# A change to a kernel

A Trainium2 kernel in raw Bass. Each change is traced through the code before it is run; then its result is given, and at the end why.

## The inputs

From the reference program:

~~~python
kernel_name = 'mk_vit_tower_d1_tok_img1024_r4_7b8331'
~~~

The reference program's inputs, by name, type and shape:

~~~text
x: float32 [8, 512, 256, 4]
L0_tok_weight: float32 [256, 4]
L0_tok_weighted_sum: float32 [256, 256]
L0_attn_qkv_w: float32 [768, 256]
L0_attn_qkv_b: float32 [768]
L0_attn_out_w: float32 [256, 256]
L0_attn_out_b: float32 [256]
L0_ffn_Wg: float32 [256, 8]
L0_ffn_bg: float32 [8]
L0_ffn_W1: float32 [8, 256, 1024]
L0_ffn_b1: float32 [8, 1024]
L0_ffn_W2: float32 [8, 1024, 256]
L0_ffn_b2: float32 [8, 256]
~~~

## The kernel

This version passes the check below. Parts that the changes do not touch are left out, as marked.

~~~python
from contextlib import ExitStack
import concourse.bass as bass
from concourse import mybir
F32 = mybir.dt.float32
F32R = mybir.dt.float32r
F16 = mybir.dt.float16
I32 = mybir.dt.int32
ALU = mybir.AluOpType
ACT = mybir.ActivationFunctionType
AX = mybir.AxisListType
P = 128
BATCHES = 8
TOKENS = 512
TT = TOKENS // P
D = 256
DK = D // P
TAPS = 4
XK = D * TAPS // P
HEADS = 16
HD = D // HEADS
GROUPS = HEADS // 4
QKV = 3 * D
EXPERTS = 8
HIDDEN = 1024
HM = HIDDEN // P
CHUNKS = EXPERTS * HM
LAG = 3
HBUFS = 4
UNITS = GROUPS * TT
LN_EPS = 1e-5
NORM_EPS = 1e-12
SCORE_SCALE = HD ** -0.5
ONE_BITS = 127 << 23
EXPONENT = 0x7F800000
RSQRT_GUESS = 0x5F3759DF
TOP = 2.0 ** 14
FLOOR = 2.0 ** -40
def attention_order(alone=False, sooner=0.0):
    steps = []
    for t in range(TT):
        steps += [(MIX[t - 1] - 0.05 if t else 0.3, "split", t), (MIX[t], "mix", t),
                  (9.0 - sooner + 1.5 * t, "ln1_turn", t), (10.55 - sooner + 1.5 * t, "qkv", t),
                  (10.6 - sooner + 1.5 * t, "rotate", t),
                  (UNIT[max(t - 1, 0)] + 0.1 * min(t, 1), "unit", t), (UNIT[t] + 0.3, "stack", t)]
    steps += [(6.8, "ln1", 0), (15.7 - sooner, "qk_norm", 0), (24.0, "out_bias", 0)]
    if alone:
        early = ["mix_weights 0", "split_half 0", "mix_weights 1", "split_half 1", "split 1", "split 2", "mix 0",
                 "split 3", "mix 1", "projections 0", "ln1_half 0", "mix 2", "mix 3", "ln1_turn 0", "ln1_turn 1",
                 "ln1_half 1", "qkv 0", "rotate 0", "ln1_turn 2", "qkv 1", "rotate 1", "ln1_turn 3", "qkv 2",
                 "rotate 2", "qkv 3", "rotate 3", "qk_norm 0", "unit 0", "unit 1", "stack 0", "unit 2", "stack 1",
                 "unit 3", "stack 2", "stack 3", "projections 1"]
        steps = [(0.1 * k, name.split()[0], int(name.split()[1])) for k, name in enumerate(early)]
        steps.append((30.0, "out_bias", 0))
    first = 25.6
    for n in range(2 * UNITS):
        steps.append((first + PACE * n, "scores", n))
    for u in range(UNITS):
        steps.append((first + PACE * min(2 * u + 3, 2 * UNITS) + 1e-6, "weigh", u))
    for g in range(GROUPS):
        steps += [(first + PACE * (8 * (g + 1) + 1) + 0.15, "out_copy", g),
                  (first + PACE * (8 * (g + 1) + 3) + 0.2, "out_turn", g)]
    tail = first + PACE * (2 * UNITS + 4) + 1
    for t in range(TT):
        steps += [(tail + t, "att_turn", t), (tail + t + 1.1, "project", t), (tail + 7.6 + 0.8 * t, "ln2_turn", t),
                  (tail + 8.5 + 0.8 * t, "logits", t)]
    steps += [(tail + 5.2, "ln2", 0), (tail + 11.2, "gates", 0), (tail + 12.7, "gates_turn", 0),
              (tail + 13.7, "bias2", 0)]
    steps.sort(key=lambda s: s[0])
    return steps
PACE = 0.66
MIX = [2.1, 3.5, 4.9, 6.3]
UNIT = [18.55, 19.4, 20.2, 21.0]
PIECES = 4
# ... lines 74 to 112 left out
def exps_first(order):
    order = list(order)
    for k in range(len(order) - 1):
        if order[k][0] == "f1" and order[k + 1][0] in ("scores", "gates"):
            order[k], order[k + 1] = order[k + 1], order[k]
    return order
class Signal:
    def __init__(self, sem, per_batch):
        self.sem, self.per_batch = sem, per_batch
    def at(self, batch, count):
        return batch * self.per_batch + count
def wait(eng, signal, batch, count):
    value = signal.at(batch, count)
    if not (isinstance(value, int) and value <= 0):
        eng.wait_ge(signal.sem, value)
class Chain:
    def __init__(self, sem):
        self.sem, self.count = sem, 0
    def link(self, eng, ins):
        ins.then_inc(self.sem, 1)
        self.count += 1
        eng.wait_ge(self.sem, self.count)
def build(nc, x_t, mix_w, mix_sum_t, qkv_w_t, qkv_b, out_w_t, out_b, gate_w, gate_b, w1, b1_t, w2, b2,
          rope_cos, rope_sin, unit, out):
    first_order, second_order, merged, last_order = bodies()
    w1_parts = nc.dram_tensor("w1_parts", [EXPERTS, P, 2, DK, HIDDEN], F16, kind="Internal").ap()
    maxima_rows = nc.dram_tensor("maxima_rows", [EXPERTS - 2, P, 3], F32, kind="Internal").ap()
    w2_parts = nc.dram_tensor("w2_parts", [EXPERTS, P, 2, HM, D], F16, kind="Internal").ap()
    with ExitStack() as ctx:
        def sb(name, shape, dt=F32):
            return ctx.enter_context(nc.sbuf_tensor(name, shape, dt))
        def bank(name):
            return ctx.enter_context(nc.psum_tensor(name, [P, 512], F32))
        def two_banks(name):
            return ctx.enter_context(nc.psum_tensor(name, [P, 2, 512], F32))
        def sem(name):
            return ctx.enter_context(nc.semaphore(name))
        def signal(name, per_batch):
            return Signal(sem(name), per_batch)
        ident = sb("ident", [P, P])
        mix = sb("mix", [P, 2, XK, D], F32R)
        qkvw = sb("qkvw", [P, 2, DK, QKV], F32R)
        outw = sb("outw", [P, 2, DK, D], F32R)
        qkvb = sb("qkvb", [P, QKV])
# ... lines 157 to 164 left out
        cos = sb("cos", [P, TT, HD])
        sin = sb("sin", [P, TT, HD])
# ... lines 167 to 171 left out
        resid = sb("resid", [P, TT, D])
# ... lines 173 to 175 left out
        qk = sb("qk", [P, TT, 2 * D])
        tmp_a = sb("tmp_a", [P, 2 * D])
        tmp_b = sb("tmp_b", [P, 2 * D])
# ... lines 179 to 181 left out
        v1 = sb("v1", [P, TT, HEADS, 2, HD])
# ... lines 183 to 194 left out
        stats = sb("stats", [P, TT, 2, 3])
# ... lines 196 to 225 left out
        bank_s = [both_s[:, i, :] for i in range(2)]
# ... lines 227 to 232 left out
        tile_ps = [b[:, 0:DK * P].rearrange("p (k t) -> p k t", t=P) for b in (bank_m, bank_o)]
        consts_in = sem("consts_in")
        pool_consts = sem("pool_consts")
        b2_in = sem("b2_in")
        b2_made = Chain(sem("b2_made"))
        mix_in = [sem(f"mix_in{i}") for i in range(2)]
        proj_in = [sem(f"proj_in{i}") for i in range(2)]
        mix_made = [sem(f"mix_made{i}") for i in range(2)]
        set_hi = sem("set_hi")
        set_lo = sem("set_lo")
# ... lines 243 to 256 left out
        x_hi = signal("x_hi", 2 * TT)
        x_lo = signal("x_lo", 2 * TT)
        x_used = signal("x_used", 2 * TT)
        mixed_out = signal("mixed_out", 2 * TT)
        ln1_out = signal("ln1_out", TT)
        ln1_turned = signal("ln1_turned", TT)
        ln1_hi = signal("ln1_hi", TT)
        ln1_lo = signal("ln1_lo", TT)
        resid_biased = signal("resid_biased", 1)
        qkv_done = signal("qkv_done", TT)
        qkv_out = signal("qkv_out", 2 * TT)
        squared = signal("squared", TT)
        cosined = signal("cosined", TT)
        summed = signal("summed", TT)
# ... lines 271 to 296 left out
        att_v = Chain(sem("att_v"))
# ... lines 298 to 306 left out
        def x_rows(b, t):
            return spare_w1[:, t - 2] if b == 0 and t >= 2 else xraw[t % 2]
        def x_parts(b, t, half):
            return odd_x[half] if b == 0 and t % 2 else (xh[:, half_x[half]], xl[:, half_x[half]])
        def x_landed(eng, b, t):
            if b == 0 and t >= 2:
                eng.wait_ge(x_first[t - 2], 16)
            else:
                wait(eng, x_in[t % 2], b, 16 * (t // 2 + 1) - (16 if b else 0))
        def x_free(eng, b, t, half):
            back = 2 if b == 0 else 1
            if t >= back or b:
                wait(eng, x_used, b, 2 * (t - back) + half + 1)
        def score_banks(n, alone):
            return both_h if alone and n % 2 else both_s
        def qkv_banks(t, alone):
            return bank_h if alone and t % 2 else bank_s
        def stack_slots(t, a):
            stack_t = stacks[t % 2]
            high, low = ((stack_t[:, 0, :, 0:4:2, :], stack_t[:, 0, :, 1:4:2, :]) if a == 0 else
                         (stack_t[:, 1, :, 0:2, :], stack_t[:, 1, :, 2:4, :]))
            values = units_at[:, t % 2, a * D:(a + 1) * D].rearrange("p (h d) -> p h d", d=HD)
            return high, low, values.unsqueeze(2).broadcast_to([P, HEADS, 2, HD])
        def piece(p, part):
            half, quarter = divmod(p % PIECES, PIECES // 2)
            w = (w2s if half else w1s)[p // PIECES % 2]
            cut = slice(1024 * quarter, 1024 * (quarter + 1))
            return (w[:, part].rearrange("p k n -> p (k n)")[:, cut],
                    raw[:, 2048 * half:2048 * (half + 1)][:, cut], scl[:, half:half + 1])
        def run(eng, steps):
            def ordered(steps_):
                return exps_first(steps_) if eng is nc.scalar else steps_
            for stage, n in ordered(first_order):
                steps(stage, n, 0 if stage == "f1" else None, 0)
            for stage, n in ordered(second_order):
                steps(stage, n, 0, 1)
            for i in range(1, BATCHES - 1):
                for stage, n in ordered(merged):
                    steps(stage, n, i, i + 1)
            for stage, n in last_order:
                steps(stage, n, BATCHES - 1, None)
# ... lines 348 to 350 left out
        raw_qkv = spare_w2[:, 0:DK * QKV]
        raw_out = spare_w2[:, DK * QKV:DK * (QKV + D)]
        made = probs[0][:].rearrange("p j t -> p (j t)")
        half_x = [slice(XK // 2 * i, XK // 2 * (i + 1)) for i in range(2)]
        half_mix = [slice(XK // 2 * D * i, XK // 2 * D * (i + 1)) for i in range(2)]
        flat_mix = [mix[:, part].rearrange("p k o -> p (k o)") for part in range(2)]
        def make_mix(eng, half):
            rows = made.rearrange("p (k o) -> p k o", o=D)
            eng.wait_ge(mix_in[0], 32)
            if half:
                eng.wait_ge(mix_in[1], 16)
            for k in range(XK)[half_x[half]]:
                ins = eng.tensor_tensor(rows[:, k, :], sums[:, k % DK, :], taps[:, k // DK, :], ALU.mult)
            ins.then_inc(mix_made[half], 1)
        @block.sync
        def _(sp):
            def load_x(b, tiles):
                for t in tiles:
                    if b:
                        wait(sp, x_lo, b, 2 * (t - 1))
                        wait(sp, x_hi, b, 2 * (t - 1))
                    sp.dma_start(x_rows(b, t)[:], x_t[b * TT + t])\
                        .then_inc(x_first[t - 2] if b == 0 and t >= 2 else x_in[t % 2].sem, 16)
            sp.dma_start(sums, mix_sum_t.rearrange("(k p) o -> p k o", p=P)).then_inc(mix_in[0], 16)
            sp.dma_start(taps[:, 0:TAPS // 2], mix_w[0:TAPS // 2].partition_broadcast(P)).then_inc(mix_in[0], 16)
            load_x(0, [0])
            sp.dma_start(taps[:, TAPS // 2:TAPS], mix_w[TAPS // 2:TAPS].partition_broadcast(P))\
              .then_inc(mix_in[1], 16)
            load_x(0, [1, 2, 3])
            sp.dma_start(raw_qkv.rearrange("p (k n) -> p k n", k=DK),
                         qkv_w_t.rearrange("(k p) n -> p k n", p=P)).then_inc(proj_in[0], 16)
            sp.dma_start(raw_out.rearrange("p (k n) -> p k n", k=DK),
                         out_w_t.rearrange("(k p) n -> p k n", p=P)).then_inc(proj_in[1], 16)
            for dst, src in ((ident, unit), (qkvb, qkv_b.partition_broadcast(P)), (cos, rope_cos), (sin, rope_sin),
                             (outb, out_b.partition_broadcast(P)), (gatew, gate_w.rearrange("(k p) e -> p k e", p=P)),
                             (gateb, gate_b.partition_broadcast(P)), (b1raw, b1_t)):
                sp.dma_start(dst[:], src).then_inc(consts_in, 16)
            for part in range(3):
                sp.dma_start(b2raw[part * EXPERTS:(part + 1) * EXPERTS], b2).then_inc(b2_in, 16)
            def load_raw_w1(e):
                if e:
                    sp.wait_ge(parts_lo, PIECES * (e - 1) + PIECES // 2)
                else:
                    sp.wait_ge(set_lo, 2)
                sp.dma_start(raw[:, 0:2048].rearrange("p (k n) -> p k n", k=DK),
                             w1[e].rearrange("(k p) n -> p k n", p=P)).then_inc(raw_in[0], 16)
            def load_raw_w2(e):
                if e:
                    sp.wait_ge(parts_lo, PIECES * e)
                sp.dma_start(raw[:, 2048:4096].rearrange("p (k n) -> p k n", k=HM),
                             w2[e].rearrange("(k p) n -> p k n", p=P)).then_inc(raw_in[1], 16)
            def share_maxima(e):
                sp.wait_ge(maxima, 3 * (e + 1))
                sp.dma_start(maxima_rows[e - 2], mx[:]).then_inc(maxima_out, 16)
                sp.wait_ge(maxima_out, 16 * (e - 1))
                sp.wait_ge(scales, e)
                wait(sp, b2_done, 1, 0)
                sp.dma_start(mxs, maxima_rows[e - 2].partition_broadcast(P)).then_inc(maxima_in, 16)
            def load_raw(e):
                load_raw_w1(e)
                load_raw_w2(e)
            def store_parts(e):
                sp.wait_ge(parts_hi, PIECES * (e + 1))
                sp.wait_ge(parts_lo, PIECES * (e + 1))
                sp.dma_start(w1_parts[e], w1s[e % 2][:]).then_inc(parts_out[e % 2], 16)
                sp.dma_start(w2_parts[e], w2s[e % 2][:]).then_inc(parts_out[e % 2], 16)
            def load_expert(b, e):
                s = e % 2
                wait(sp, z_ready, b, HM * (e - 1))
                sp.dma_start(w1s[s][:], w1_parts[e]).then_inc(w1_in[s].sem, 16)
                wait(sp, f2_done, b, HM * (e - 1))
                sp.dma_start(w2s[s][:], w2_parts[e]).then_inc(w2_in[s].sem, 16)
            def turn_stacks(b, tiles):
                for t in tiles:
                    for a in range(2):
                        wait(sp, stack_ready, b, 2 * t + a + 1)
                        if t == 0:
                            wait(sp, scored, b, 0)
                        else:
                            wait(sp, stack_turned[a], b, 16 * t)
                        sp.dma_start_transpose((qt, kt)[a][:, :, t * P:(t + 1) * P],
                                               stacks[t % 2][:, a].rearrange("p h s d -> p (h s d)"))\
                          .then_inc(stack_turned[a].sem, 16)
            def store(b):
                for half in range(2):
                    tiles = slice(TT // 2 * half, TT // 2 * (half + 1))
                    wait(sp, acc_done, b, EXPERTS * TT - TT // 2 * (1 - half))
                    sp.dma_start(out[b].rearrange("(t p) d -> p t d", p=P)[:, tiles], accs[b % 2][:, tiles])\
                      .then_inc(stored.sem, 16)
# ... lines 440 to 482 left out
        def _(pool):
            def steps(stage, n, fb, ab):
                if stage == "f1":
                    wait(pool, h_hi, fb, 2 * (n + 1))
                    wait(pool, f2_done, fb, n - HBUFS + 1)
                    pool.tensor_tensor(hl[n % HBUFS][:], h32[n % 2][:], hh[n % HBUFS][:], ALU.subtract)\
                        .then_inc(h_lo.sem, 1)
                elif stage == "rotate":
                    wait(pool, qkv_out, ab, 2 * n + 1)
                    wait(pool, summed, ab, n)
                    wait(pool, b2_done, ab, 0)
                    pool.tensor_tensor(tmp_a[:].rearrange("p (h d) -> p h d", d=HD),
                                       qk[:, n, :].rearrange("p (h d) -> p h d", d=HD),
                                       cos[:, n, :].unsqueeze(1).broadcast_to([P, 2 * HEADS, HD]), ALU.mult)\
                        .then_inc(cosined.sem, 1)
                elif stage == "reduce":
                    pool.wait_ge(maxima, 3 * (n + 1))
                    if n:
                        pool.wait_ge(scales, n)
                    pool.partition_all_reduce(mxr[:], mx[:], P, bass.bass_isa.ReduceOp.max).then_inc(maxima_all, 1)
                elif stage == "out_bias":
                    wait(pool, ln1_out, ab, TT)
                    if fb is None:
                        wait(pool, scored, ab, 2)
                    pool.tensor_tensor(resid[:], resid[:], outb[:].unsqueeze(1).broadcast_to([P, TT, D]),
                                       ALU.add).then_inc(resid_biased.sem, 1)
            pool.memset(v1[:, :, :, 1, :], 1.0).then_inc(pool_consts, 1)
            pool.wait_ge(consts_in, 16 * 8)
            run(pool, steps)
        @block.scalar
        def _(act):
            def copy(out_ap, in_ap):
                return act.activation(out_ap, in_ap, ACT.Copy)
            def split_x(b, t, halves):
                x_landed(act, b, t)
                for half in halves:
                    x_free(act, b, t, half)
                    copy(x_parts(b, t, half)[0], x_rows(b, t)[:, half_x[half]]).then_inc(x_hi.sem, 1)
            def steps(stage, n, fb, ab):
                if stage == "split":
# ... lines 523 to 525 left out
                elif stage == "mix_weights":
                    act.wait_ge(mix_made[n], 1)
                    copy(flat_mix[0][:, half_mix[n]], made[:, half_mix[n]]).then_inc(set_hi, 1)
                elif stage == "projections":
                    w, cut = ((qkvw, raw_qkv), (outw, raw_out))[n]
                    act.wait_ge(proj_in[n], 16)
                    copy(w[:, 0].rearrange("p k n -> p (k n)"), cut).then_inc(set_hi, 1)
                elif stage == "ln1_turn":
                    wait(act, ln1_turned, ab, n + 1)
                    if n >= 2:
                        wait(act, qkv_done, ab, n - 1)
                    wait(act, projected, ab, 0)
                    copy(turned_h[:, n % 2], tile_ps[n % 2]).then_inc(ln1_hi.sem, 1)
                elif stage == "rotate":
                    wait(act, qkv_out, ab, 2 * n + 1)
                    wait(act, weighed, ab, 0)
                    act.activation(squares[n], qk[:, n, :], ACT.Square).then_inc(squared.sem, 1)
                elif stage == "stack":
                    wait(act, qk_unit, ab, n + 1)
                    for a in range(2):
# ... lines 546 to 548 left out
                        high, _, unit_qk = stack_slots(n, a)
                        copy(high, unit_qk).then_inc(stack_hi.sem, 1)
                elif stage == "scores":
                    u, half = divmod(n, 2)
# ... lines 553 to 603 left out
        def _(pe):
            def parts(out_ap, high, low, w, lo_w, start=True, stop=True):
                n = len(high)
                for k in range(n):
                    pe.matmul(out_ap, high[k], w[k], start=start and k == 0, stop=False, skip_group_check=True)
                    pe.matmul(out_ap, high[k], lo_w[k], start=False, stop=False, skip_group_check=True)
                    last = pe.matmul(out_ap, low[k], w[k], start=False, stop=stop and k == n - 1,
                                     skip_group_check=True)
                return last
            def turn(signal_, t, source):
                for k in range(DK):
                    last = pe.transpose(tile_ps[t % 2][:, k, :], source(k), ident[:])
                last.then_inc(signal_.sem, 1)
            def steps(stage, n, fb, ab):
                if stage == "mix":
                    wait(pe, mixed_out, ab, 2 * (n - 1))
                    if n < 2:
                        wait(pe, accn_ready, ab, 0)
                    for half in range(2):
                        if n == 0 and fb is None:
                            pe.wait_ge(set_lo, half + 1)
                        wait(pe, x_hi, ab, 2 * n + half + 1)
                        wait(pe, x_lo, ab, 2 * n + half + 1)
                        ks = range(XK)[half_x[half]]
                        high, low = x_parts(ab, n, half)
                        last = parts(bank_s[n % 2][:, 0:D], [high[:, k % (XK // 2), :] for k in ks], [low[:, k % (XK // 2), :] for k in ks],
                                     [mix[:, 0, k, :] for k in ks], [mix[:, 1, k, :] for k in ks],
                                     start=half == 0, stop=half == 1)
                        last.then_inc(x_used.sem, 1)
                elif stage == "ln1_turn":
                    wait(pe, ln1_out, ab, n + 1)
# ... lines 635 to 638 left out
                    else:
                        wait(pe, gt_out, ab, 0)
                    if n == 0 and fb is None:
                        pe.wait_ge(consts_in, 16 * 8)
                    turn(ln1_turned, n, lambda k: normed[:, n, k * P:(k + 1) * P])
                elif stage == "qkv":
                    wait(pe, ln1_hi, ab, n + 1)
                    wait(pe, ln1_lo, ab, n + 1)
                    wait(pe, mixed_out, ab, 2 * TT)
                    if fb is None and n >= 2:
                        wait(pe, qkv_out, ab, 2 * (n - 1))
                    elif fb is not None:
                        wait(pe, qkv_out, ab, 2 * n)
                    at_qk, at_v = qkv_banks(n, fb is None)
                    if n == 0 and fb is None:
                        pe.wait_ge(set_lo, 3)
                    high = [turned_h[:, n % 2, k, :] for k in range(DK)]
                    low = [turned_l[:, n % 2, k, :] for k in range(DK)]
                    parts(at_qk[:, :], high, low, [qkvw[:, 0, k, 0:2 * D] for k in range(DK)],
                          [qkvw[:, 1, k, 0:2 * D] for k in range(DK)])
                    last = parts(at_v[:, 0:D], high, low, [qkvw[:, 0, k, 2 * D:QKV] for k in range(DK)],
                                 [qkvw[:, 1, k, 2 * D:QKV] for k in range(DK)])
                    last.then_inc(qkv_done.sem, 1)
                elif stage == "scores":
                    (g, tile), half = divmod(n // 2, TT), n % 2
                    if n == 0:
                        for turned in stack_turned:
                            wait(pe, turned, ab, 16 * TT)
                        wait(pe, qkv_out, ab, 2 * TT)
                    wait(pe, exped, ab, n - (1 if fb is None else 0))
                    for j in range(2):
                        h = 4 * g + 2 * half + j
                        lo = 64 * j
                        pe.matmul(score_banks(n, fb is None)[:, j, :], kt[lo:lo + 64, h // 2, tile * P:(tile + 1) * P],
                                  qt[lo:lo + 64, h // 2, :], start=True, stop=True).then_inc(scored.sem, 1)
                elif stage == "weigh":
                    g, tile = divmod(n, TT)
                    wait(pe, exped, ab, 2 * (n + 1))
                    if n == 0:
                        wait(pe, qkv_out, ab, 2 * TT)
                        wait(pe, ln1_lo, ab, TT)
                        if fb is None:
                            pe.wait_ge(pool_consts, 1)
                    if tile == 0:
                        wait(pe, o_out, ab, g)
                    for j in range(4):
# ... lines 685 to 704 left out
                elif stage == "project":
                    wait(pe, att_hi, ab, n + 1)
                    wait(pe, att_lo, ab, n + 1)
                    wait(pe, exped, ab, 2 * UNITS)
                    wait(pe, h2_out, ab, n - 1)
                    if n == 0 and fb is None:
                        pe.wait_ge(set_lo, 4)
                    last = parts(bank_s[n % 2][:, 0:D], [turned_h[:, n % 2, k, :] for k in range(DK)],
                                 [turned_l[:, n % 2, k, :] for k in range(DK)], [outw[:, 0, k, :] for k in range(DK)],
                                 [outw[:, 1, k, :] for k in range(DK)])
# ... lines 715 to 783 left out
        def _(dve):
            def rsqrt(v, cut):
                a, b, c = y1[:, cut], y2[:, cut], y3[:, cut]
                att_v.link(dve, dve.tensor_scalar(b.bitcast(I32), v.bitcast(I32), 1, None,
                                                  ALU.logical_shift_right))
                att_v.link(dve, dve.tensor_scalar(a.bitcast(I32), b.bitcast(I32), -1.0, float(RSQRT_GUESS),
                                                  ALU.mult, ALU.add))
                for _ in range(3):
                    att_v.link(dve, dve.scalar_tensor_tensor(b, a, -0.5, a, ALU.mult, ALU.mult))
                    att_v.link(dve, dve.tensor_tensor(c, b, v, ALU.mult))
                    att_v.link(dve, dve.scalar_tensor_tensor(a, c, 1.5, a, ALU.add, ALU.mult))
            def norm_scale(tiles):
                st, g, m, v = stats[:, tiles], gap[:, tiles], mean[:, tiles], var[:, tiles]
                dve.tensor_tensor(g, st[:, :, 0, 1], st[:, :, 1, 1], ALU.subtract)
                dve.tensor_tensor(m, st[:, :, 0, 1], st[:, :, 1, 1], ALU.add)
                att_v.link(dve, dve.tensor_tensor(v, st[:, :, 0, 2], st[:, :, 1, 2], ALU.add))
                dve.tensor_scalar(m, m, 0.5, None, ALU.mult)
                dve.tensor_scalar(v, v, 1.0 / D, LN_EPS, ALU.mult, ALU.add)
                att_v.link(dve, dve.scalar_tensor_tensor(g, g, 0.25, g, ALU.mult, ALU.mult))
                att_v.link(dve, dve.tensor_tensor(v, v, g, ALU.add))
                rsqrt(v, tiles)
            def split_x(b, t, halves):
                x_landed(dve, b, t)
                for half in halves:
                    high, low = x_parts(b, t, half)
                    wait(dve, x_hi, b, 2 * t + half + 1)
                    x_free(dve, b, t, half)
                    dve.tensor_tensor(low, x_rows(b, t)[:, half_x[half]], high.bitcast(F32), ALU.subtract)\
                        .then_inc(x_lo.sem, 1)
            def steps(stage, n, fb, ab):
# ... lines 814 to 817 left out
                elif stage == "mix_weights":
                    if n == 0:
                        make_mix(dve, 0)
                        make_mix(dve, 1)
                    dve.wait_ge(set_hi, n + 1)
                    dve.wait_ge(mix_made[n], 1)
                    dve.tensor_tensor(flat_mix[1][:, half_mix[n]], made[:, half_mix[n]],
                                      flat_mix[0][:, half_mix[n]].bitcast(F32), ALU.subtract).then_inc(set_lo, 1)
                elif stage == "projections":
                    w, cut = ((qkvw, raw_qkv), (outw, raw_out))[n]
                    high, low = (w[:, part].rearrange("p k n -> p (k n)") for part in range(2))
                    dve.wait_ge(set_hi, 3 + n)
                    dve.tensor_tensor(low, cut, high.bitcast(F32), ALU.subtract).then_inc(set_lo, 1)
                elif stage == "mix":
                    wait(dve, x_used, ab, 2 * (n + 1))
                    dve.tensor_copy(resid[:, n, :], bank_s[n % 2][:, 0:D]).then_inc(mixed_out.sem, 1)
                    dve.bn_stats(stats[:, n].rearrange("p h s -> p (h s)"), bank_s[n % 2][:, 0:D])\
                       .then_inc(mixed_out.sem, 1)
                elif stage == "ln1":
                    wait(dve, mixed_out, ab, 2 * TT)
                    norm_scale(slice(0, TT))
                    wait(dve, ln2_turned, ab, 0)
                    for t in range(TT):
                        dve.tensor_scalar(normed[:, t, :], resid[:, t, :], mean[:, t:t + 1], y1[:, t:t + 1],
                                          ALU.subtract, ALU.mult).then_inc(ln1_out.sem, 1)
                elif stage == "ln1_half":
                    wait(dve, mixed_out, ab, TT * (n + 1))
                    norm_scale(slice(TT // 2 * n, TT // 2 * (n + 1)))
                    for t in range(TT // 2 * n, TT // 2 * (n + 1)):
                        dve.tensor_scalar(normed[:, t, :], resid[:, t, :], mean[:, t:t + 1], y1[:, t:t + 1],
                                          ALU.subtract, ALU.mult).then_inc(ln1_out.sem, 1)
                elif stage == "ln1_turn":
                    if n == 0 and fb is None:
                        dve.wait_ge(consts_in, 16 * 8)
                    wait(dve, ln1_hi, ab, n + 1)
                    if n >= 2:
                        wait(dve, qkv_done, ab, n - 1)
                    dve.tensor_tensor(turned_l[:, n % 2], tile_ps[n % 2], turned_h[:, n % 2].bitcast(F32),
                                      ALU.subtract)\
                       .then_inc(ln1_lo.sem, 1)
                elif stage == "qkv":
                    wait(dve, qkv_done, ab, n + 1)
                    if n == 0:
                        wait(dve, weighed, ab, 0)
                    at_qk, at_v = qkv_banks(n, fb is None)
                    dve.tensor_tensor(qk[:, n, :], at_qk[:, :], qkvb[:, 0:2 * D], ALU.add).then_inc(qkv_out.sem, 1)
                    dve.tensor_tensor(v1[:, n, :, 0, :], at_v[:, 0:D].rearrange("p (h d) -> p h d", d=HD),
                                      qkvb[:, 2 * D:QKV].rearrange("p (h d) -> p h d", d=HD), ALU.add)\
                       .then_inc(qkv_out.sem, 1)
                elif stage == "rotate":
                    row = qk[:, n, :]
                    wait(dve, qkv_out, ab, 2 * n + 1)
                    pairs = row.rearrange("p (h f two) -> p h f two", f=HD // 2, two=2)
                    swapped = tmp_b[:].rearrange("p (h f two) -> p h f two", f=HD // 2, two=2)
                    sines = sin[:, n, :].rearrange("p (f two) -> p f two", two=2)
                    for side in range(2):
                        s = sines[:, :, side].unsqueeze(1).broadcast_to([P, 2 * HEADS, HD // 2])
                        ins = dve.tensor_tensor(swapped[:, :, :, side], pairs[:, :, :, 1 - side], s, ALU.mult)
                    att_v.link(dve, ins)
                    wait(dve, cosined, ab, n + 1)
                    wait(dve, squared, ab, n + 1)
# ... lines 879 to 998 left out
                elif stage == "parts":
                    high, _, _ = piece(n, 0)
                    low, cut, scale = piece(n, 1)
                    if n < 2 * PIECES:
                        dve.tensor_scalar(high, cut, scale, None, ALU.mult).then_inc(parts_hi, 1)
                    dve.wait_ge(parts_hi, n + 1)
                    dve.scalar_tensor_tensor(low, cut, scale, high, ALU.mult, ALU.subtract).then_inc(parts_lo, 1)
            def stack_b2():
                dve.wait_ge(b2_in, 16 * 3)
                dve.wait_ge(consts_in, 16 * 8)
                b2_made.link(dve, dve.tensor_copy(b2sb[:], b2raw[:]))
                dve.tensor_reduce(b2low[:], ident[0:3 * EXPERTS, 2 * EXPERTS:3 * EXPERTS], AX.X, ALU.add)
                b2_made.link(dve, dve.scalar_tensor_tensor(b2raw[:], b2sb[:].bitcast(F32), -2.0, b2raw[:],
                                                           ALU.mult, ALU.add))
                b2_made.link(dve, dve.scalar_tensor_tensor(b2sb[:], b2raw[:], b2low[:], b2sb[:].bitcast(F32),
                                                           ALU.mult, ALU.add))
# ... lines 1015 to 1035 left out
_OUTS = [((8, 512, 256), "float32")]
def _rope_tables(np):
    pos = np.arange(TOKENS, dtype=np.float32)
    half = HD // 2
    inv = (np.float32(1.0) / np.power(np.float32(2500), np.arange(half, dtype=np.float32) / np.float32(half)))
    theta = (pos[:, None] * inv.astype(np.float32)[None, :]).astype(np.float32)
    s, c = np.sin(theta), np.cos(theta)
    cos = np.repeat(c, 2, axis=1)
    sin = np.stack([-s, s], axis=-1).reshape(TOKENS, HD)
    return [np.ascontiguousarray(a.reshape(TT, P, HD).transpose(1, 0, 2)).astype(np.float32) for a in (cos, sin)]
def kernel(**inputs):
# ... lines 1047 to 1052 left out
    cos, sin = _rope_tables(_np)
# ... lines 1054 to 1073 left out
    for name, a in laid.items():
        a = _np.ascontiguousarray(a)
        arrays[f"in_{name}_dram"] = a
        args.append(nc.dram_tensor(f"in_{name}_dram", a.shape, _mybir.dt.from_np(a.dtype), kind="ExternalInput").ap())
    for n, (shape, dtype) in enumerate(_OUTS):
        dt = _mybir.dt.from_np(_np.dtype(dtype))
        args.append(nc.dram_tensor(f"out_{n}_dram", shape, dt, kind="ExternalOutput").ap())
# ... lines 1081 to 1085 left out
~~~

## The check

Each version is built for the chip and then run in the instruction-level simulator with its race detector on. The run must end, and the outputs must be finite and agree with the reference within bounds. A version can fail by a data race, a semaphore race, a deadlock, NaN or inf, wrong values, a read of memory that it has not written, or a refusal by the build. The simulator fills memory that was never written with NaN and refuses most reads of bytes that still belong to an earlier tile.

## Change 1, to the kernel above

~~~diff
--- before.py
+++ after.py
@@ -32,7 +32,10 @@
 SCORE_SCALE = HD ** -0.5
 ONE_BITS = 127 << 23
 EXPONENT = 0x7F800000
-RSQRT_GUESS = 0x5F3759DF
+RSQRT_GUESS = 0x5F1FFFF9
+FIRST_STEP = 0.703952253
+FIRST_GAP = 2.38924456
+THIRD = 0.375
 TOP = 2.0 ** 14
 FLOOR = 2.0 ** -40
 def attention_order(alone=False, sooner=0.0):
@@ -233,6 +236,10 @@
         tile_ps = [b[:, 0:DK * P].rearrange("p (k t) -> p k t", t=P) for b in (bank_m, bank_o)]
         consts_in = sem("consts_in")
         pool_consts = sem("pool_consts")
+        rope_in = sem("rope_in")
+        rope_apart = sem("rope_apart")
+        qk_apart = sem("qk_apart")
+        proj_lo = sem("proj_lo")
         b2_in = sem("b2_in")
         b2_made = Chain(sem("b2_made"))
         mix_in = [sem(f"mix_in{i}") for i in range(2)]
@@ -257,14 +264,17 @@
         x_hi = signal("x_hi", 2 * TT)
         x_lo = signal("x_lo", 2 * TT)
         x_used = signal("x_used", 2 * TT)
-        mixed_out = signal("mixed_out", 2 * TT)
+        mixed_out = signal("mixed_out", TT)
+        resid_out = signal("resid_out", TT)
         ln1_out = signal("ln1_out", TT)
         ln1_turned = signal("ln1_turned", TT)
         ln1_hi = signal("ln1_hi", TT)
         ln1_lo = signal("ln1_lo", TT)
         resid_biased = signal("resid_biased", 1)
         qkv_done = signal("qkv_done", TT)
-        qkv_out = signal("qkv_out", 2 * TT)
+        qkv_out = signal("qkv_out", TT)
+        v_out = signal("v_out", TT)
+        v_biased = sem("v_biased")
         squared = signal("squared", TT)
         cosined = signal("cosined", TT)
         summed = signal("summed", TT)
@@ -354,6 +364,12 @@
         half_x = [slice(XK // 2 * i, XK // 2 * (i + 1)) for i in range(2)]
         half_mix = [slice(XK // 2 * D * i, XK // 2 * D * (i + 1)) for i in range(2)]
         flat_mix = [mix[:, part].rearrange("p k o -> p (k o)") for part in range(2)]
+        apart = raw_qkv.rearrange("p (k n) -> p k n", k=DK)
+        raw_bias = tmp_a[:, 0:2 * D]
+        raw_cos, raw_sin = (tmp_b[:, i * TT * HD:(i + 1) * TT * HD] for i in range(2))
+        def split_pairs(eng, out_ap, in_ap):
+            return eng.tensor_copy(out_ap.rearrange("p (h s f) -> p h s f", s=2, f=HD // 2),
+                                   in_ap.rearrange("p (h f s) -> p h s f", s=2, f=HD // 2))
         def make_mix(eng, half):
             rows = made.rearrange("p (k o) -> p k o", o=D)
             eng.wait_ge(mix_in[0], 32)
@@ -381,7 +397,11 @@
                          qkv_w_t.rearrange("(k p) n -> p k n", p=P)).then_inc(proj_in[0], 16)
             sp.dma_start(raw_out.rearrange("p (k n) -> p k n", k=DK),
                          out_w_t.rearrange("(k p) n -> p k n", p=P)).then_inc(proj_in[1], 16)
-            for dst, src in ((ident, unit), (qkvb, qkv_b.partition_broadcast(P)), (cos, rope_cos), (sin, rope_sin),
+            for dst, src in ((raw_bias, qkv_b[0:2 * D].partition_broadcast(P)),
+                             (raw_cos, rope_cos.rearrange("p t d -> p (t d)")),
+                             (raw_sin, rope_sin.rearrange("p t d -> p (t d)"))):
+                sp.dma_start(dst, src).then_inc(rope_in, 16)
+            for dst, src in ((ident, unit), (qkvb[:, 2 * D:QKV], qkv_b[2 * D:QKV].partition_broadcast(P)),
                              (outb, out_b.partition_broadcast(P)), (gatew, gate_w.rearrange("(k p) e -> p k e", p=P)),
                              (gateb, gate_b.partition_broadcast(P)), (b1raw, b1_t)):
                 sp.dma_start(dst[:], src).then_inc(consts_in, 16)
@@ -487,8 +507,21 @@
                     wait(pool, f2_done, fb, n - HBUFS + 1)
                     pool.tensor_tensor(hl[n % HBUFS][:], h32[n % 2][:], hh[n % HBUFS][:], ALU.subtract)\
                         .then_inc(h_lo.sem, 1)
+                elif stage == "projections" and n == 0:
+                    pool.wait_ge(set_hi, 3)
+                    pool.tensor_tensor(qkvw[:, 1, :, 0:2 * D], qk[:, 0:DK, :], qkvw[:, 0, :, 0:2 * D].bitcast(F32),
+                                       ALU.subtract)
+                    pool.tensor_tensor(qkvw[:, 1, :, 2 * D:QKV], apart[:, :, 2 * D:QKV],
+                                       qkvw[:, 0, :, 2 * D:QKV].bitcast(F32), ALU.subtract).then_inc(proj_lo, 1)
+                elif stage == "unit" and fb is None:
+                    wait(pool, v_out, ab, n + 1)
+                    pool.tensor_tensor(v1[:, n, :, 0, :], v1[:, n, :, 0, :],
+                                       qkvb[:, 2 * D:QKV].rearrange("p (h d) -> p h d", d=HD), ALU.add)\
+                        .then_inc(v_biased, 1)
                 elif stage == "rotate":
-                    wait(pool, qkv_out, ab, 2 * n + 1)
+                    wait(pool, qkv_out, ab, n + 1)
+                    if n == 0 and ab == 0:
+                        pool.wait_ge(rope_apart, 1)
                     wait(pool, summed, ab, n)
                     wait(pool, b2_done, ab, 0)
                     pool.tensor_tensor(tmp_a[:].rearrange("p (h d) -> p h d", d=HD),
@@ -507,7 +540,16 @@
                     pool.tensor_tensor(resid[:], resid[:], outb[:].unsqueeze(1).broadcast_to([P, TT, D]),
                                        ALU.add).then_inc(resid_biased.sem, 1)
             pool.memset(v1[:, :, :, 1, :], 1.0).then_inc(pool_consts, 1)
-            pool.wait_ge(consts_in, 16 * 8)
+            pool.wait_ge(proj_in[0], 16)
+            for k in range(DK):
+                ins = split_pairs(pool, qk[:, k, :], apart[:, k, 0:2 * D])
+            ins.then_inc(qk_apart, 1)
+            pool.wait_ge(rope_in, 16 * 3)
+            split_pairs(pool, qkvb[:, 0:2 * D], raw_bias)
+            for dst, src in ((cos, raw_cos), (sin, raw_sin)):
+                ins = split_pairs(pool, dst[:].rearrange("p t d -> p (t d)"), src)
+            ins.then_inc(rope_apart, 1)
+            pool.wait_ge(consts_in, 16 * 6)
             run(pool, steps)
         @block.scalar
         def _(act):
@@ -527,9 +569,22 @@
                     act.wait_ge(mix_made[n], 1)
                     copy(flat_mix[0][:, half_mix[n]], made[:, half_mix[n]]).then_inc(set_hi, 1)
                 elif stage == "projections":
-                    w, cut = ((qkvw, raw_qkv), (outw, raw_out))[n]
                     act.wait_ge(proj_in[n], 16)
-                    copy(w[:, 0].rearrange("p k n -> p (k n)"), cut).then_inc(set_hi, 1)
+                    if n == 0:
+                        copy(qkvw[:, 0, :, 2 * D:QKV], apart[:, :, 2 * D:QKV])
+                        act.wait_ge(qk_apart, 1)
+                        copy(qkvw[:, 0, :, 0:2 * D], qk[:, 0:DK, :]).then_inc(set_hi, 1)
+                    else:
+                        copy(outw[:, 0].rearrange("p k n -> p (k n)"), raw_out).then_inc(set_hi, 1)
+                elif stage == "mix" and fb is None:
+                    wait(act, x_used, ab, 2 * (n + 1))
+                    copy(resid[:, n, :], bank_s[n % 2][:, 0:D]).then_inc(resid_out.sem, 1)
+                elif stage == "qkv" and fb is None:
+                    wait(act, qkv_done, ab, n + 1)
+                    if n == 0:
+                        act.wait_ge(pool_consts, 1)
+                    copy(v1[:, n, :, 0, :],
+                         qkv_banks(n, True)[1][:, 0:D].rearrange("p (h d) -> p h d", d=HD)).then_inc(v_out.sem, 1)
                 elif stage == "ln1_turn":
                     wait(act, ln1_turned, ab, n + 1)
                     if n >= 2:
@@ -537,7 +592,7 @@
                     wait(act, projected, ab, 0)
                     copy(turned_h[:, n % 2], tile_ps[n % 2]).then_inc(ln1_hi.sem, 1)
                 elif stage == "rotate":
-                    wait(act, qkv_out, ab, 2 * n + 1)
+                    wait(act, qkv_out, ab, n + 1)
                     wait(act, weighed, ab, 0)
                     act.activation(squares[n], qk[:, n, :], ACT.Square).then_inc(squared.sem, 1)
                 elif stage == "stack":
@@ -616,7 +671,8 @@
                 last.then_inc(signal_.sem, 1)
             def steps(stage, n, fb, ab):
                 if stage == "mix":
-                    wait(pe, mixed_out, ab, 2 * (n - 1))
+                    wait(pe, mixed_out, ab, n - 1)
+                    wait(pe, resid_out, ab, n - 1)
                     if n < 2:
                         wait(pe, accn_ready, ab, 0)
                     for half in range(2):
@@ -639,19 +695,22 @@
                     else:
                         wait(pe, gt_out, ab, 0)
                     if n == 0 and fb is None:
-                        pe.wait_ge(consts_in, 16 * 8)
+                        pe.wait_ge(consts_in, 16 * 6)
                     turn(ln1_turned, n, lambda k: normed[:, n, k * P:(k + 1) * P])
                 elif stage == "qkv":
                     wait(pe, ln1_hi, ab, n + 1)
                     wait(pe, ln1_lo, ab, n + 1)
-                    wait(pe, mixed_out, ab, 2 * TT)
+                    wait(pe, mixed_out, ab, TT)
+                    wait(pe, resid_out, ab, TT)
                     if fb is None and n >= 2:
-                        wait(pe, qkv_out, ab, 2 * (n - 1))
+                        wait(pe, qkv_out, ab, n - 1)
+                        wait(pe, v_out, ab, n - 1)
                     elif fb is not None:
-                        wait(pe, qkv_out, ab, 2 * n)
+                        wait(pe, qkv_out, ab, n)
+                        wait(pe, v_out, ab, n)
                     at_qk, at_v = qkv_banks(n, fb is None)
                     if n == 0 and fb is None:
-                        pe.wait_ge(set_lo, 3)
+                        pe.wait_ge(proj_lo, 1)
                     high = [turned_h[:, n % 2, k, :] for k in range(DK)]
                     low = [turned_l[:, n % 2, k, :] for k in range(DK)]
                     parts(at_qk[:, :], high, low, [qkvw[:, 0, k, 0:2 * D] for k in range(DK)],
@@ -664,7 +723,8 @@
                     if n == 0:
                         for turned in stack_turned:
                             wait(pe, turned, ab, 16 * TT)
-                        wait(pe, qkv_out, ab, 2 * TT)
+                        wait(pe, qkv_out, ab, TT)
+                        wait(pe, v_out, ab, TT)
                     wait(pe, exped, ab, n - (1 if fb is None else 0))
                     for j in range(2):
                         h = 4 * g + 2 * half + j
@@ -675,10 +735,10 @@
                     g, tile = divmod(n, TT)
                     wait(pe, exped, ab, 2 * (n + 1))
                     if n == 0:
-                        wait(pe, qkv_out, ab, 2 * TT)
+                        wait(pe, v_out, ab, TT)
                         wait(pe, ln1_lo, ab, TT)
                         if fb is None:
-                            pe.wait_ge(pool_consts, 1)
+                            pe.wait_ge(v_biased, TT)
                     if tile == 0:
                         wait(pe, o_out, ab, g)
                     for j in range(4):
@@ -708,7 +768,7 @@
                     wait(pe, exped, ab, 2 * UNITS)
                     wait(pe, h2_out, ab, n - 1)
                     if n == 0 and fb is None:
-                        pe.wait_ge(set_lo, 4)
+                        pe.wait_ge(set_lo, 3)
                     last = parts(bank_s[n % 2][:, 0:D], [turned_h[:, n % 2, k, :] for k in range(DK)],
                                  [turned_l[:, n % 2, k, :] for k in range(DK)], [outw[:, 0, k, :] for k in range(DK)],
                                  [outw[:, 1, k, :] for k in range(DK)])
@@ -788,10 +848,13 @@
                                                   ALU.logical_shift_right))
                 att_v.link(dve, dve.tensor_scalar(a.bitcast(I32), b.bitcast(I32), -1.0, float(RSQRT_GUESS),
                                                   ALU.mult, ALU.add))
-                for _ in range(3):
-                    att_v.link(dve, dve.scalar_tensor_tensor(b, a, -0.5, a, ALU.mult, ALU.mult))
-                    att_v.link(dve, dve.tensor_tensor(c, b, v, ALU.mult))
-                    att_v.link(dve, dve.scalar_tensor_tensor(a, c, 1.5, a, ALU.add, ALU.mult))
+                att_v.link(dve, dve.scalar_tensor_tensor(b, a, -FIRST_STEP * THIRD, a, ALU.mult, ALU.mult))
+                att_v.link(dve, dve.tensor_tensor(c, b, v, ALU.mult))
+                att_v.link(dve, dve.scalar_tensor_tensor(a, c, FIRST_STEP * FIRST_GAP * THIRD, a, ALU.add, ALU.mult))
+                att_v.link(dve, dve.scalar_tensor_tensor(b, a, THIRD ** -2, a, ALU.mult, ALU.mult))
+                att_v.link(dve, dve.tensor_tensor(c, b, v, ALU.mult))
+                att_v.link(dve, dve.scalar_tensor_tensor(b, c, -10.0 / 3.0, c, ALU.add, ALU.mult))
+                att_v.link(dve, dve.scalar_tensor_tensor(a, b, 5.0, a, ALU.add, ALU.mult))
             def norm_scale(tiles):
                 st, g, m, v = stats[:, tiles], gap[:, tiles], mean[:, tiles], var[:, tiles]
                 dve.tensor_tensor(g, st[:, :, 0, 1], st[:, :, 1, 1], ALU.subtract)
@@ -824,31 +887,34 @@
                     dve.tensor_tensor(flat_mix[1][:, half_mix[n]], made[:, half_mix[n]],
                                       flat_mix[0][:, half_mix[n]].bitcast(F32), ALU.subtract).then_inc(set_lo, 1)
                 elif stage == "projections":
-                    w, cut = ((qkvw, raw_qkv), (outw, raw_out))[n]
-                    high, low = (w[:, part].rearrange("p k n -> p (k n)") for part in range(2))
-                    dve.wait_ge(set_hi, 3 + n)
-                    dve.tensor_tensor(low, cut, high.bitcast(F32), ALU.subtract).then_inc(set_lo, 1)
+                    if n == 0:
+                        return
+                    high, low = (outw[:, part].rearrange("p k n -> p (k n)") for part in range(2))
+                    dve.wait_ge(set_hi, 4)
+                    dve.tensor_tensor(low, raw_out, high.bitcast(F32), ALU.subtract).then_inc(set_lo, 1)
                 elif stage == "mix":
                     wait(dve, x_used, ab, 2 * (n + 1))
-                    dve.tensor_copy(resid[:, n, :], bank_s[n % 2][:, 0:D]).then_inc(mixed_out.sem, 1)
+                    if fb is not None:
+                        dve.tensor_copy(resid[:, n, :], bank_s[n % 2][:, 0:D]).then_inc(resid_out.sem, 1)
                     dve.bn_stats(stats[:, n].rearrange("p h s -> p (h s)"), bank_s[n % 2][:, 0:D])\
                        .then_inc(mixed_out.sem, 1)
                 elif stage == "ln1":
-                    wait(dve, mixed_out, ab, 2 * TT)
+                    wait(dve, mixed_out, ab, TT)
                     norm_scale(slice(0, TT))
                     wait(dve, ln2_turned, ab, 0)
                     for t in range(TT):
                         dve.tensor_scalar(normed[:, t, :], resid[:, t, :], mean[:, t:t + 1], y1[:, t:t + 1],
                                           ALU.subtract, ALU.mult).then_inc(ln1_out.sem, 1)
                 elif stage == "ln1_half":
-                    wait(dve, mixed_out, ab, TT * (n + 1))
+                    wait(dve, mixed_out, ab, TT // 2 * (n + 1))
                     norm_scale(slice(TT // 2 * n, TT // 2 * (n + 1)))
+                    wait(dve, resid_out, ab, TT // 2 * (n + 1))
                     for t in range(TT // 2 * n, TT // 2 * (n + 1)):
                         dve.tensor_scalar(normed[:, t, :], resid[:, t, :], mean[:, t:t + 1], y1[:, t:t + 1],
                                           ALU.subtract, ALU.mult).then_inc(ln1_out.sem, 1)
                 elif stage == "ln1_turn":
                     if n == 0 and fb is None:
-                        dve.wait_ge(consts_in, 16 * 8)
+                        dve.wait_ge(consts_in, 16 * 6)
                     wait(dve, ln1_hi, ab, n + 1)
                     if n >= 2:
                         wait(dve, qkv_done, ab, n - 1)
@@ -860,19 +926,23 @@
                     if n == 0:
                         wait(dve, weighed, ab, 0)
                     at_qk, at_v = qkv_banks(n, fb is None)
+                    if n == 0 and ab == 0:
+                        dve.wait_ge(rope_apart, 1)
+                        dve.wait_ge(proj_lo, 1)
                     dve.tensor_tensor(qk[:, n, :], at_qk[:, :], qkvb[:, 0:2 * D], ALU.add).then_inc(qkv_out.sem, 1)
-                    dve.tensor_tensor(v1[:, n, :, 0, :], at_v[:, 0:D].rearrange("p (h d) -> p h d", d=HD),
-                                      qkvb[:, 2 * D:QKV].rearrange("p (h d) -> p h d", d=HD), ALU.add)\
-                       .then_inc(qkv_out.sem, 1)
+                    if fb is not None:
+                        dve.tensor_tensor(v1[:, n, :, 0, :], at_v[:, 0:D].rearrange("p (h d) -> p h d", d=HD),
+                                          qkvb[:, 2 * D:QKV].rearrange("p (h d) -> p h d", d=HD), ALU.add)\
+                           .then_inc(v_out.sem, 1)
                 elif stage == "rotate":
                     row = qk[:, n, :]
-                    wait(dve, qkv_out, ab, 2 * n + 1)
-                    pairs = row.rearrange("p (h f two) -> p h f two", f=HD // 2, two=2)
-                    swapped = tmp_b[:].rearrange("p (h f two) -> p h f two", f=HD // 2, two=2)
-                    sines = sin[:, n, :].rearrange("p (f two) -> p f two", two=2)
+                    wait(dve, qkv_out, ab, n + 1)
+                    pairs = row.rearrange("p (h s f) -> p h s f", s=2, f=HD // 2)
+                    swapped = tmp_b[:].rearrange("p (h s f) -> p h s f", s=2, f=HD // 2)
+                    sines = sin[:, n, :].rearrange("p (s f) -> p s f", s=2)
                     for side in range(2):
-                        s = sines[:, :, side].unsqueeze(1).broadcast_to([P, 2 * HEADS, HD // 2])
-                        ins = dve.tensor_tensor(swapped[:, :, :, side], pairs[:, :, :, 1 - side], s, ALU.mult)
+                        s = sines[:, side].unsqueeze(1).broadcast_to([P, 2 * HEADS, HD // 2])
+                        ins = dve.tensor_tensor(swapped[:, :, side], pairs[:, :, 1 - side], s, ALU.mult)
                     att_v.link(dve, ins)
                     wait(dve, cosined, ab, n + 1)
                     wait(dve, squared, ab, n + 1)
@@ -1005,7 +1075,7 @@
                     dve.scalar_tensor_tensor(low, cut, scale, high, ALU.mult, ALU.subtract).then_inc(parts_lo, 1)
             def stack_b2():
                 dve.wait_ge(b2_in, 16 * 3)
-                dve.wait_ge(consts_in, 16 * 8)
+                dve.wait_ge(consts_in, 16 * 6)
                 b2_made.link(dve, dve.tensor_copy(b2sb[:], b2raw[:]))
                 dve.tensor_reduce(b2low[:], ident[0:3 * EXPERTS, 2 * EXPERTS:3 * EXPERTS], AX.X, ALU.add)
                 b2_made.link(dve, dve.scalar_tensor_tensor(b2raw[:], b2sb[:].bitcast(F32), -2.0, b2raw[:],
~~~

### Trace

1. The hunks in order.
- Constants: a new rsqrt guess, `FIRST_STEP`, `FIRST_GAP`, `THIRD`.
- Semaphores: adds `rope_in`, `rope_apart`, `qk_apart`, `proj_lo`, `resid_out`, `v_out`, `v_biased`; `mixed_out` and `qkv_out` drop to TT per batch.
- Views: `apart`, `raw_bias` (tmp_a), `raw_cos`/`raw_sin` (tmp_b), `split_pairs`.
- SP: three loads on `rope_in`; six on `consts_in`.
- Pool: a preamble into qk, qkvb, cos and sin; the qkvw low part; the v bias in "unit".
- ACT: qkvw high in two copies, batch 0's resid copy, batch 0's v copy.
- PE: wait counts.
- DVE: rsqrt, projections, mix, ln1, qkv, rotate, `stack_b2` wait.

2. rsqrt. `b = a*(-FIRST_STEP*THIRD)*a`, `c = b*v`, then `a = (c + FIRST_STEP*FIRST_GAP*THIRD)*a` gives THIRD·y, with y = 0.70395·a·(2.38924 − v·a²). Next, `b = a*THIRD**-2*a` = y², c = h = v·y², b = (h − 10/3)·h, and a = (b+5)·0.375·y = y·(15 − 10h + 3h²)/8. That is the third-order step. A first error near 1e-3 becomes about 1e-9. The integer guess passes through fp32 with steps of 128 near 2^30, which is negligible. Every dependent pair goes through `att_v.link`, whose count follows the calls. Values stay right.

3. Load counts. `consts_in` has ident, qkvb upper, outb, gatew, gateb and b1raw: 6, and the waits say `16 * 6`. `rope_in` has three, and Pool waits `16 * 3`. A stale `16 * 8` wait could only be in the omitted lines; all printed ones were changed.

4. Layout. Is the new pair order consistent? q and k weight columns, bias, cos and sin all go from (h f s) to (h s f). Each head's 16 numbers are permuted alike in q and k, so norms and dot products keep their value. In rotate, side 0 takes `pairs[:, :, 1] * sines[:, 0]`, the −s half; side 1 takes `pairs[:, :, 0] * sines[:, 1]`. Shapes are [128, 32, 8] throughout. `pairs[:, :, 1 - side]` and `swapped[:, :, side]` agree. v columns are not permuted and their bias is the unpermuted upper third. The formula is preserved.

5. Staging in qk. Pool writes qk rows 0 and 1 after `proj_in[0]` and increments `qk_apart`; ACT waits for it before its second copy, and `set_hi` becomes 3. Pool waits for 3, reads qk and apart, and increments `proj_lo` on its second subtract. DVE writes qk[:, 0] only after `dve.wait_ge(proj_lo, 1)`, which also covers row 1. PE qkv 0 waits for `proj_lo`. Does an increment on the later Pool instruction cover the earlier one? A Q7 core starts N+1 only after its share of N, and completion needs all eight cores, so it does. Whether sums, taps, odd_x or other early views share qk, tmp_a or tmp_b is in omitted lines.

6. Staging in tmp_a and tmp_b. Pool reads them and increments `rope_apart`. Pool's rotate 0 waits for it before writing tmp_a and reading cos, which also settles the dependence between Pool cores. DVE waits for it in qkv 0, before reading qkvb[:, 0:512], reading sin or writing tmp_b in rotate. Closed.

7. set counters. `set_hi`: mix 1, 2, then projections 3, 4; DVE waits 4 for outw. `set_lo`: 1, 2, then 3 for outw; PE project waits 3. `load_raw_w1` waits 2, reached by mix_weights. Some reads of spare_w2 moved to Pool; DVE's later `parts` writes follow its `proj_lo` wait if they come after qkv 0. Their place is in the omitted `bodies`.

8. mix, batch 0. PE n = 2 waits mixed_out 1 and resid_out 1; n = 3 waits 2 and 2; qkv 0 waits 4 and 4 before bank_s is reused. ln1_half 0 waits 2 and 2, half 1 waits 4 and 4. For batch 1, DVE increments both, and PE waits 4+n−1. The final batch 7, n = 3, waits 30. The counts agree with one increment per tile.

9. Two incrementers. Can `resid_out` be met by the wrong one? ACT gives 1..4 in batch 0. DVE waits for 4 in ln1_half 1 before it increments to 5. For `v_out`, ACT gives 1..4; PE qkv 0 of batch 1 waits v_out 4 before its qkv_done, which DVE needs before incrementing to 5. Pool's wait for 4 precedes `v_biased` 4, which PE's weigh 0 needs in the preceding batch. No ambiguous wait appears.

10. PSUM in mix. ACT `copy(resid[:, n, :], bank_s[n % 2][:, 0:D])` and DVE `bn_stats(... bank_s[n % 2][:, 0:D])` both wait only for `x_used` 2(n+1). For n = 0 both read bank_s[0], all quadrants, and nothing separates them. The Trainium skill's PSUM page counts two reads from different engines on one bank and quadrant as a collision on silicon. There is no write, so it is not an ordinary memory race; whether the simulator's detector flags a pair of reads is not printed. This stays open as the strongest suspicion. In qkv, DVE reads the q/k bank and ACT the v bank: `at_qk` and `at_v` are separate banks of the pair, so the problem does not recur.

11. v1. Pool's memset fills slot 1; ACT waits `pool_consts` and copies slot 0; Pool "unit" n waits v_out n+1, adds the bias in place and increments `v_biased`; PE weigh 0 waits 4. The memset precedes those on Pool. The next batch's DVE v1 write waits `weighed` in its qkv 0.

12. Deadlock over the early list. ACT: split 2 needs x_used 1 and 2, from PE mix 0, which needs only set_lo and tile 0. ACT mix 0 follows; split 3 needs PE mix 1, which waits on no resid. ACT mix 1, then projections 0 needs `qk_apart` from Pool's independent preamble. PE mix 2 and 3 need resid 1 and 2, already issued. ACT ln1_turn 0 and 1 follow mix 3. ACT qkv 0 follows PE qkv 0, which needs Pool's projections 0, which needs set_hi 3, issued earlier by ACT. PE qkv 2 needs v_out 1, before ACT's ln1_turn 2. Pool's unit steps come after its rotates. No cycle.

13. Legality. Pool's new operands are all SBUF; its copies have three free dimensions. ACT reads PSUM and writes SBUF. F32R high and low parts are written by ACT and Pool instructions with F32R outputs. SBUF does not grow; seven semaphores are added.

14. Weighing. Values, counts and hand-offs close on the printed lines. The riskiest access is batch 0's paired read of bank_s by ACT and DVE; for memory ordering it closes on PE's waits for both `mixed_out` and `resid_out`, while the read-read bank collision does not close. Aliases in omitted lines come second. The forecast leans to a pass, with a bank conflict as the main alternative.

Verdict before the run: it passes the check (chance of passing: 64 in 100).

### Result

The version failed with a data race.

~~~text
PsumBankConflict: PSUM bank conflict (core 0): DVE READ(bank_s) and the earlier Activation READ(bank_s) both use PSUM bank 0, partitions 0-31, and nothing orders them: the earlier instruction is Activation instruction #9 and engine DVE is only synchronized with Activation instructions through #8.
Prior Instruction I-2424 : ACT Activation wait:S[x_used]>=2 out=[dt.float32@resid_set:[[1024, 128], [1, 256]]] in=[dt.float32@bank_s_set:[[1024, 128], [1, 256]], 0, 1, 0] func=ActivationFunctionType.Copy  update:S[resid_out]++1
Current Instruction I-21335 : DVE BNStats wait:S[x_used]>=2 out=[dt.float32@stats_set:[[24, 128], [1, 6]]] in=[dt.float32@bank_s_set:[[1024, 128], [1, 256]]]  update:S[mixed_out]++1
~~~

## Trying a fix

Step 10 found this. Both instructions carry `S[x_used]>=2`, so n = 0 in batch 0: Activation #9 and DVE BNStats read bank 0. A repair can order them; letting ACT wait for `mixed_out` n + 1 keeps the statistics first.

~~~diff
--- before.py
+++ after.py
@@ -579,4 +579,5 @@
                 elif stage == "mix" and fb is None:
                     wait(act, x_used, ab, 2 * (n + 1))
+                    wait(act, mixed_out, ab, n + 1)
                     copy(resid[:, n, :], bank_s[n % 2][:, 0:D]).then_inc(resid_out.sem, 1)
                 elif stage == "qkv" and fb is None:
~~~

Each ACT copy now follows the `bn_stats` of its tile, and PE already waits for both before reusing the bank. No cycle appears: DVE needs `resid_out` 2 in `ln1_half` 0, before its mix 2, and ACT mix 0 and 1 need only DVE mix 0 and 1. The qkv readers use separate banks on the printed lines. The remaining risk is a second fault hidden by this early stop, such as an omitted alias of `qk`, `tmp_a` or `tmp_b`. Chance of passing: 80 in 100.

The patched version passed the check.

The run confirms that the wait cures the fault; the patched version was not run on a chip. A DVE wait for `resid_out` n + 1 before `bn_stats` would order the two reads too. That batch 0 follows the printed `early` list, and that `bank_h` gives the odd tiles of qkv two separate banks, rest on left-out lines; the run shows no deadlock and no further conflict. The forecast's "need only DVE mix 0 and 1" is false: ACT's mix also waits for `x_used`, which PE posts after its wait for DVE's `x_lo`; these come earlier, so no cycle follows.

## Why change 1 failed

The Trainium skill's PSUM page decides the case: two engines may not use one bank and quadrant at once, even when both only read. Before the change `tensor_copy` and `bn_stats` both ran on DVE, so no second engine read the bank in the `mix` step. A chip is exposed too: the page measures ScalarE-read against VectorE-read as `PSUM_COLLISION` (status 1004), with mostly wrong data for colliding readers.

The trace in hindsight. Step 10 found the exact pair and stated the rule, then left it open: "whether the simulator's detector flags a pair of reads is not printed". The rule it cited counts read with read as a collision, and no printed line makes DVE wait for ACT's copy before `bn_stats`, or ACT for `bn_stats` before its copy; DVE first waits on `resid_out` in `ln1_half`. The access was therefore a fault before the run, and the doubt about the detector was no ground for a pass.

Step 14 then named this the riskiest access and said that it does not close, yet forecast a pass. Its remark that the pair closes "for memory ordering" on PE's waits answers another question: those waits protect the reads from the next matmul, not from each other.

The counts in steps 3, 7, 8 and 9 hold on recount. The second suspicion, aliases in omitted lines, named no fault; the patched version keeps those staging areas and passes.

To carry over. When one of two accesses to the same bank and quadrant of PSUM moves to another engine, require that waits order the two, directly or through a third engine, even if both only read; a shared wait on the producer and a later wait by the next writer do not separate two readers.
